# A change to a kernel

A Trainium2 kernel in raw Bass. Each change is traced through the code before it is run; then its result is given, and at the end why.

## The kernel

This version passes the check below. Parts that the changes do not touch are left out, as marked.

~~~python
from contextlib import ExitStack
import concourse.bass as bass
from concourse import mybir
from concourse.alu_op_type import AluOpType as ALU
ACT = mybir.ActivationFunctionType
AX = mybir.AxisListType
F32 = mybir.dt.float32
I32 = mybir.dt.int32
BF16 = mybir.dt.bfloat16
P = 128
C = 64
J = 4
F = J * C
TG = 8
GE = TG * P
SLOTS = 4
WINDOW = 80
EPS = 1e-5
WEIGHT_PARTS = (("w_lin", 2 * P), ("w_self", 2 * P), ("w_back", 2 * P), ("w_m1", P), ("w_m2", P), ("w_m3", P),
                ("w_m4", 2 * F), ("poly0", 5), ("poly1", 4), ("affine", 3))
WEIGHT_COLUMNS = sum(width for _name, width in WEIGHT_PARTS)
class Shapes:
    def __init__(self, nodes, edges):
# ... lines 24 to 26 left out
        self.half = self.pairs * P
        self.rows = 2 * self.half
        self.second = nodes - self.half
# ... lines 30 to 34 left out
def at_least(engine, semaphore, value):
    if isinstance(value, int) and value <= 0:
        return
    engine.wait_ge(semaphore, value)
def clear(engine, passed):
    engine.sem_inc(passed, 1)
def run_steps(engine, step, steps, extra):
    first = 2 * SLOTS
    last = steps - SLOTS
    for g in range(min(first, steps)):
        step(g // SLOTS, g % SLOTS)
    if last > first:
        with engine.Fori(first // SLOTS, last // SLOTS) as i:
            for u in range(SLOTS):
                step(i, u)
# ... lines 50 to 63 stand in the diff
def build(nc, x_cm, src_idx, dst_pt, dst_rows, first_dst, sh_in, rbf_in, w_up_dram, table_dram, out, sizes):
    sz = sizes
    G = sz.groups
    with ExitStack() as top:
        def sem(name):
            return top.enter_context(nc.semaphore(name))
        def keep(name, shape, dt=F32):
            return top.enter_context(nc.sbuf_tensor(name, shape, dt))
        up_dram = nc.dram_tensor("up_rows", (sz.rows, F), F32, kind="Internal").ap()
        sums_dram = nc.dram_tensor("message_sums", (sz.sum_rows, F), F32, kind="Internal").ap()
        identity = keep("identity", [P, P])
        fold_halves = keep("fold_halves", [P, P])
        x = keep("x", [P, J, sz.half])
        w_up = keep("w_up", [P, 2, P])
        table = keep("table", [P, WEIGHT_COLUMNS])
        at = 0
        parts = {}
        for name, width in WEIGHT_PARTS:
            parts[name] = table[:, at:at + width]
            at += width
        w_m4 = parts["w_m4"]
        zeros = keep("zeros", [P, F])
        eps_col = keep("eps_col", [P, 1])
# ... lines 87 to 95 left out
        with ExitStack() as ctx:
            def sb(name, shape, dt=F32):
                return ctx.enter_context(nc.sbuf_tensor(name, shape, dt))
# ... lines 99 to 104 left out
            x_ring = [sb(f"x_ring{s}", [P, J, CH * P]) for s in range(2)]
            rows_f = sb("rows_f", [P, G])
            far = sb("far", [P, 4])
            up_sb = [sb(f"up_sb{s}", [P, CH, 2, J, C]) for s in range(2)]
            up_ps = [[ctx.enter_context(nc.psum_tensor(f"up_ps{s}_{q}", [P, J, 2, C], F32))
# ... lines 110 to 125 left out
            def _(sp):
                sp.dma_start(w_up[:, :, :].rearrange("p v c -> p (v c)"), w_up_dram).then_inc(w_up_in, 16)
                def load(i, s):
                    k = 2 * i + s
                    at_least(sp, up_done, CH * (k - 1))
                    at_least(sp, x_kept, k - 1)
                    sp.dma_start(x_ring[s][:, :, :],
                                 x_cm[:, :, bass.ds(k * (CH * P), CH * P)]).then_inc(x_in[s], 16)
                load(0, 0)
                load(0, 1)
                sp.dma_start(dst_i[:, :], dst_pt).then_inc(dst_in, 16)
                sp.dma_start(base_i[:, :], first_dst.to_broadcast([P, G])).then_inc(dst_in, 16)
                sp.dma_start(table[:, :], table_dram).then_inc(table_in, 16)
                in_pairs(sp, load, chunks, 2)
                for s in range(2):
                    sp.wait_ge(up_out[s], 32 * ((chunks + 1 - s) // 2))
            @block.gpsimd
            def _(pool):
                nc.gpsimd.memset(identity[:, :], 0.0).then_inc(patterns, 1)
# ... lines 145 to 148 left out
                nc.gpsimd.affine_select(out=identity[:, :], in_=identity[:, :], compare_op=ALU.not_equal,
# ... lines 150 to 155 left out
            def _(act):
                def project(i, s):
                    k = 2 * i + s
                    at_least(act, up_out[s], 32 * i)
# ... lines 160 to 164 left out
                    for h in range(2):
                        act.dma_start(
                            up_dram[bass.ds(k * (CH * P) + h * sz.half, CH * P), :]
# ... lines 168 to 170 left out
                in_pairs(act, project, chunks)
            @block.vector
            def _(dve):
                nc.vector.memset(zeros[:, :], 0.0)
                nc.vector.memset(ones[:, :], 1.0)
                nc.vector.memset(eps_col[:, :], EPS).then_inc(dve_step, 1)
                def keep_nodes(i, s):
                    k = 2 * i + s
                    dve.wait_ge(x_in[s], 16 * (i + 1))
                    nc.vector.tensor_copy(x[:, :, bass.ds(k * (CH * P), CH * P)],
                                          x_ring[s][:, :, :]).then_inc(x_kept, 1)
                def patterns_and_fold():
# ... lines 183 to 185 left out
                    for h in range(2):
                        cols = slice(h * C, (h + 1) * C)
                        nc.vector.tensor_tensor(fold_halves[:, cols], identity[:, 0:C], identity[:, C:P], ALU.add)
                def relative_destinations():
                    dve.wait_ge(dst_in, 32)
                    nc.vector.tensor_copy(base_f[:, :], base_i[:, :]).then_inc(dve_step, 1)
                    nc.vector.tensor_tensor(rel[:, :].rearrange("p (g t) -> p g t", t=TG),
                                            dst_i[:, :].rearrange("p (g t) -> p g t", t=TG),
                                            base_i[:, :].unsqueeze(2).to_broadcast([P, G, TG]), ALU.subtract)
# ... lines 195 to 199 left out
                def find_misfits():
                    nc.vector.tensor_reduce(far[:, 0:1], rel[:, :], AX.X, ALU.max)
                    nc.vector.tensor_reduce(far[:, 1:2], rel[:, :], AX.X, ALU.min).then_inc(dve_step, 1)
# ... lines 203 to 207 left out
                def scale_dot_weights():
                    dve.wait_ge(table_in, 16)
                    for h in range(2):
                        dots = w_m4[:, h * F + 2 * C:h * F + 3 * C]
                        nc.vector.tensor_scalar(dots, dots, float(3.0 ** -0.5), None, ALU.mult).then_inc(dve_step, 1)
# ... lines 213 to 218 left out
                in_pairs(dve, keep_nodes, chunks, len(stages))
# ... lines 220 to 224 left out
            def _(pe):
                pe.wait_ge(w_up_in, 16)
                def project(i, s):
                    k = 2 * i + s
                    pe.wait_ge(x_in[s], 16 * (i + 1))
                    at_least(pe, copied, CH * (k - 1))
                    for q in range(CH):
                        for j in range(J):
                            last = nc.tensor.matmul(up_ps[s][q][:, j, :, :],
                                                    x_ring[s][:, j, q * P:(q + 1) * P],
                                                    w_up[:, min(j, 1), :], start=True, stop=True)
                        last.then_inc(up_done, 1)
                in_pairs(pe, project, chunks)
                pe.wait_ge(far_made, 1)
                nc.tensor.matmul(count_ps[:, :], ones[:, :], far[:, 0:1], start=True, stop=True).then_inc(counted, 1)
        for general in (False, True):
            edges(nc, sz, general, up_dram, sums_dram, src_idx, dst_rows, sh_in, rbf_in,
                  parts, zeros, zeroed, lane_row, lane_col, lower, rel, base_f, window_rows, misfit)
        node_phase(nc, sz, x, sums_dram, out, identity, fold_halves, parts, eps_col)
def edges(nc, sz, general, up_dram, sums_dram, src_idx, dst_rows, sh_in, rbf_in,
          parts, zeros, zeroed, lane_row, lane_col, lower, rel, base_f, window_rows, misfit):
    G = sz.groups
# ... lines 247 to 254 left out
    w_m1, w_m2, w_m3, w_m4 = parts["w_m1"][0:32, :], parts["w_m2"], parts["w_m3"], parts["w_m4"]
    with ExitStack() as ctx:
        def sb(name, shape, dt=F32):
            return ctx.enter_context(nc.sbuf_tensor(tag + name, shape, dt))
        def ps(name, shape):
            return ctx.enter_context(nc.psum_tensor(tag + name, shape, F32))
        def sem(name):
            return ctx.enter_context(nc.semaphore(tag + name))
        idx = [sb(f"idx{s}", [P, TG], I32) for s in range(SLOTS)]
        sh = [sb(f"sh{s}", [P, TG, 4]) for s in range(SLOTS)]
        rbf = [sb(f"rbf{s}", [32, 4 * P]) for s in range(SLOTS)]
        X = [sb(f"X{s}", [P, TG, C + F]) for s in range(SLOTS)]
# ... lines 267 to 269 left out
        scaled = [sb(f"scaled{s}", [P, TG, 2, C]) for s in range(2)]
        dots = [sb(f"dots{s}", [P, TG, 3, C]) for s in range(2)]
        dot01 = sb("dot01", [P, TG, C])
        part = sb("part", [P, TG, 5, C])
        msg = [sb(f"msg{s}", [P, TG, J, C]) for s in range(2)]
        hot = [sb(f"hot{s}", [P, TG, window]) for s in range(2)]
        sums = [sb(f"sums{s}", [window, F]) for s in range(2)]
# ... lines 277 to 280 left out
            before = sb("before", [P, TG, P], BF16)
# ... lines 282 to 286 left out
        tpw_ps = [ps(f"tpw_ps{b}", [P, 2, J, C]) for b in range(4)]
        sum_ps = [ps(f"sum_ps{b}", [window, F]) for b in range(2)]
        loaded = [sem(f"loaded{s}") for s in range(SLOTS)]
        gathered = [sem(f"gathered{s}") for s in range(SLOTS)]
        mm1, mm2, mm3 = sem("mm1"), sem("mm2"), sem("mm3")
# ... lines 292 to 297 stand in the diff
        hot_done = sem("hot_done")
        cross_done = sem("cross_done")
        own_done = sem("own_done")
        msg_done = sem("msg_done")
# ... lines 302 to 309 left out
        n_in = 4 if general else 3
        def chosen(engine):
            count = engine.value_load(misfit[0:1, 0:1], min_val=0, max_val=P)
            return engine.If(count > 0 if general else count < 1)
        @block.sync
        def _(sp):
            def step(i, u):
                g = SLOTS * i + u
                static = isinstance(g, int)
                if not (static and g >= G):
                    load(g, i, u)
                if static and g < SLOTS:
                    per = sz.sum_rows // P
                    part = slice(g * per // SLOTS, (g + 1) * per // SLOTS)
                    sp.dma_start(sums_dram.rearrange("(p r) f -> p r f", p=P)[:, part, :],
                                 zeros[:, :].unsqueeze(1).to_broadcast([P, part.stop - part.start, F]),
                                 ).then_inc(zeroed, 16)
                if not general and not (static and not 0 <= g - rows_lag < G):
                    at_least(sp, scattered, 16 * (g - rows_lag - SLOTS + 1))
                    sp.dma_start(sums_at[u][:, :],
                                 window_rows[0:window, bass.ds(g - rows_lag, 1)]).then_inc(rows_in[u], 16)
            def load(g, i, u):
                at_least(sp, msg_done, g - SLOTS + 1)
                sp.dma_start(idx[u][:, :], src_idx[bass.ds(g * P, P), :]).then_inc(loaded[u], 16)
                sp.dma_start(rbf[u][:, :], rbf_in[bass.ds(g * 32, 32), :]).then_inc(loaded[u], 16)
                sp.dma_start(sh[u][:, :, :].rearrange("p t k -> p (t k)"),
                             sh_in[bass.ds(g * P, P), :]).then_inc(loaded[u], 16)
                if general:
                    sp.dma_start(drow_i[u][:, :],
                                 dst_rows[bass.ds(g, 1), :].to_broadcast([P, GE])).then_inc(loaded[u], 16)
            with chosen(sp):
                run_steps(sp, step, G, 0 if general else rows_lag)
                sp.wait_ge(scattered, 16 * G * per_group)
        @block.gpsimd
        def _(pool):
            def step(i, u):
                g = SLOTS * i + u
                static = isinstance(g, int)
                if not (static and g >= G):
                    pool.wait_ge(loaded[u], 16 * n_in * (i + 1))
                    at_least(pool, msg_done, g - SLOTS + 1)
                    clear(pool, gathers_cleared)
                    for t in range(TG):
                        pool.indirect_dma_start(
                            out=X[u][:, t, C:C + F], out_offset=None, in_=up_dram[:, :],
                            in_offset=bass.IndirectOffsetOnAxis(ap=idx[u][:, t:t + 1], axis=0),
                        ).then_inc(gathered[u], 16)
                done = g - scatter_lag
                if static and not 0 <= done < G:
                    return
                before_i, before_u = slot_of(i, u, -scatter_lag)
                for t in range(per_group):
                    n = done * per_group + t
                    s = t % 2 if general else before_u % 2
                    at = sums_at[s if general else before_u]
# ... lines 365 to 367 left out
                    if static and n == 0:
                        pool.wait_ge(zeroed, 16 * SLOTS)
                    at_least(pool, scattered, 16 * n)
                    clear(pool, scatters_cleared)
                    pool.indirect_dma_start(
                        out=sums_dram[:, :],
                        out_offset=bass.IndirectOffsetOnAxis(ap=at[:, 0:1], axis=0),
                        in_=sums[s][:, :], in_offset=None, compute_op=ALU.add,
                    ).then_inc(scattered, 16)
            with chosen(pool):
                run_steps(pool, step, G, scatter_lag)
        @block.tensor
        def _(pe):
            def layer1(i, u):
                g = SLOTS * i + u
                pe.wait_ge(loaded[u], 16 * n_in * (i + 1))
                at_least(pe, act2, g)
# ... lines 385 to 394 left out
            def layer4(g, u, q):
                if q == 0:
                    pe.wait_ge(act3, g + 1)
                at_least(pe, part_done, 4 * g - 4 + q + 1)
                nc.tensor.matmul(tpw_ps[q][:, :, :, :], hid3[u % 2][:, q * P:(q + 1) * P],
                                 w_m4[:, :], start=True, stop=True).then_inc(mm4, 1)
            def reduce_group(g, u):
                pe.wait_ge(hot_done, g + 1)
                pe.wait_ge(msg_done, g + 1)
                if not general:
                    at_least(pe, sums_out, g - 1)
                for t in range(TG):
                    n = g * TG + t
                    if general:
                        at_least(pe, sums_out, 2 * (n - 1))
# ... lines 410 to 417 left out
            def step(i, u):
                g = SLOTS * i + u
                static = isinstance(g, int)
                ni, nu = slot_of(i, u, 1)
                ahead = not (static and g + 1 >= G)
                here = not (static and g >= G)
                if ahead:
# ... lines 425 to 428 left out
                if ahead:
# ... lines 430 to 433 left out
                if ahead:
                    layer3(ni, nu)
                if not (static and g < reduce_lag):
                    reduce_group(g - reduce_lag, (u - reduce_lag) % SLOTS)
            with chosen(pe):
# ... lines 439 to 441 left out
                run_steps(pe, step, G, reduce_lag)
        @block.scalar
        def _(act):
# ... lines 445 to 451 left out
            def scale_weights(g, u, q):
                if q == 0:
                    at_least(act, own_done, 2 * (g - 1))
                act.wait_ge(mm4, 4 * g + q + 1)
                for h in range(2):
                    t = q + 4 * h
                    done = nc.scalar.activation(scaled[u % 2][:, t, :, :], tpw_ps[q][:, h, 0:2, :],
                                                ACT.Copy, scale=sh[u][:, t, 0:1])
                done.then_inc(scaled_done, 1)
            def dot_products(i, u, tiles):
                g = SLOTS * i + u
                if tiles[0] == 0:
                    act.wait_ge(loaded[u], 16 * n_in * (i + 1))
                    act.wait_ge(gathered[u], 16 * TG * (i + 1))
                    at_least(act, u_done, g - 1)
                for t in tiles:
                    for k in range(3):
                        done = nc.scalar.activation(dots[u % 2][:, t, k, :],
                                                    X[u][:, t, (2 + k) * C:(3 + k) * C],
                                                    ACT.Copy, scale=sh[u][:, t, k + 1:k + 2])
                if tiles[-1] == TG - 1:
                    done.then_inc(dots_done, 1)
            def copy_sums(g, u):
                for t in range(per_group):
# ... lines 476 to 478 left out
                    at_least(act, scattered, 16 * (n - 1))
# ... lines 480 to 482 left out
            def step(i, u):
                g = SLOTS * i + u
                static = isinstance(g, int)
                ni, nu = slot_of(i, u, 1)
                ahead = not (static and g + 1 >= G)
                here = not (static and g >= G)
                if static and g < 2:
# ... lines 490 to 496 left out
                    dot_products(ni, nu, range(TG))
                    return
                if ahead:
                    silu(0, ni, nu)
                    dot_products(ni, nu, (0,))
# ... lines 502 to 504 left out
                if ahead:
                    dot_products(ni, nu, (1,))
# ... lines 507 to 509 left out
                if ahead:
                    dot_products(ni, nu, (2,))
                if here:
                    scale_weights(g, u, 3)
                if ahead:
                    silu(2, ni, nu)
                    dot_products(ni, nu, range(3, TG))
                if not (static and not 0 <= g - copy_lag < G):
                    copy_sums(g - copy_lag, (u - copy_lag) % SLOTS)
            with chosen(act):
# ... lines 520 to 526 stand in the diff
            def make_hot(g, i, u):
                if general:
                    dve.wait_ge(loaded[u], 16 * n_in * (i + 1))
                at_least(dve, summed, per_group * (g - 1))
                here = rel[:, bass.ds(g * TG, TG)].unsqueeze(2).to_broadcast([P, TG, window])
                if general:
                    nc.vector.tensor_tensor(drow_f[:, :, :], drow_i[u][:, :].rearrange("p (t e) -> p t e", t=TG),
                                            base_f[:, bass.ds(g, 1)].unsqueeze(2).to_broadcast([P, TG, P]),
# ... lines 535 to 537 left out
                else:
                    lanes = lane_row[:, 0:window].unsqueeze(1).to_broadcast([P, TG, window])
                nc.vector.tensor_tensor(hot[u % 2][:, :, :], lanes, here, ALU.is_equal).then_inc(hot_done, 1)
            def rank(g, u):
                at_least(dve, sums_out, 2 * TG * (g - 1))
                dve.wait_ge(hot_done, g + 1)
                nc.vector.tensor_tensor(before[:, :, :], hot[u % 2][:, :, :],
                                        lower[:, :].unsqueeze(1).to_broadcast([P, TG, P]), ALU.mult)
                nc.vector.tensor_tensor(dst[:, :], rel[:, bass.ds(g * TG, TG)],
                                        base_f[:, bass.ds(g, 1)].to_broadcast([P, TG]),
                                        ALU.add).then_inc(rank_step, 1)
                dve.wait_ge(rank_step, 4 * g + 2)
                nc.vector.tensor_reduce(earlier[:, :], before[:, :, :], AX.X, ALU.max)
                nc.vector.tensor_scalar(spare[:, :], dst[:, :], -1.0,
                                        float(sz.dump), ALU.mult, ALU.add).then_inc(rank_step, 1)
                dve.wait_ge(rank_step, 4 * g + 3)
                nc.vector.tensor_scalar(earlier[:, :], earlier[:, :], 0.0, None, ALU.is_gt)
                nc.vector.tensor_scalar(spare[:, :], spare[:, :], lane_col[:, 0:1], None,
                                        ALU.add).then_inc(rank_step, 1)
                dve.wait_ge(rank_step, 4 * g + 4)
                nc.vector.tensor_tensor(spare[:, :], spare[:, :], earlier[:, :], ALU.mult).then_inc(cross_done, 1)
# ... lines 559 to 565 stand in the diff
                dve.wait_ge(dot01_done, g + 1)
                nc.vector.tensor_tensor(X[u][:, :, 0:C], dot01[:, :, :], dots[u % 2][:, :, 2, :],
                                        ALU.add).then_inc(u_done, 1)
            def step(i, u):
                g = SLOTS * i + u
                static = isinstance(g, int)
                if static and g >= G:
                    return
                ahead = not (static and g + 1 >= G)
                nu = (u + 1) % SLOTS
                crosses = 2 * g + 2 if general else g + 1
                x = X[u]
                dve.wait_ge(u_done, g + 1)
                at_least(dve, msg_done, g)
                for q in range(4):
                    dve.wait_ge(scaled_done, 4 * g + q + 1)
                    nc.vector.tensor_tensor(
                        part[:, q::4, 0::4, :], tpw_ps[q][:, :, 2:4, :],
                        x[:, q::4, 0:2 * C].rearrange("p t (b c) -> p t b c", b=2), ALU.mult,
# ... lines 585 to 588 left out
                at_least(dve, summed, per_group * (g - 1))
                nc.vector.tensor_tensor(msg[u % 2][:, :, 0, :], scaled[u % 2][:, :, 0, :],
                                        x[:, :, C:2 * C], ALU.mult).then_inc(own_done, 1)
                nc.vector.tensor_tensor(msg[u % 2][:, :, 1:4, :],
                                        scaled[u % 2][:, :, 1:2, :].to_broadcast([P, TG, 3, C]),
                                        x[:, :, 2 * C:5 * C].rearrange("p t (k c) -> p t k c", k=3),
                                        ALU.mult).then_inc(own_done, 1)
                dve.wait_ge(part_done, 4 * g + 4)
                nc.vector.tensor_tensor(part[:, :, 1:4, :], part[:, :, 4:5, :].to_broadcast([P, TG, 3, C]),
                                        sh[u][:, :, 1:4].unsqueeze(3).to_broadcast([P, TG, 3, C]),
                                        ALU.mult).then_inc(cross_done, 1)
                if ahead:
# ... lines 601 to 603 left out
                nc.vector.tensor_tensor(msg[u % 2][:, :, :, :], msg[u % 2][:, :, :, :],
                                        part[:, :, 0:4, :], ALU.add).then_inc(msg_done, 1)
                if ahead:
                    sum_last(g + 1, nu)
# ... lines 608 to 618 stand in the diff
    with ExitStack() as ctx:
        def sb(name, shape, dt=F32):
            return ctx.enter_context(nc.sbuf_tensor("node_" + name, shape, dt))
        def ps(name, shape):
            return ctx.enter_context(nc.psum_tensor("node_" + name, shape, F32))
        def sem(name):
            return ctx.enter_context(nc.semaphore("node_" + name))
        o = sb("o", [P, J, sz.half])
        squares = sb("squares", [P, 3, sz.half])
        rows = [sb(f"rows{s}", [P, J, 2, C]) for s in range(2)]
        msg_t = [sb(f"msg_t{s}", [P, J, P]) for s in range(2)]
        a = [sb(f"a{s}", [P, J, P]) for s in range(2)]
        a_sq = [sb(f"a_sq{s}", [P, 3, P]) for s in range(2)]
        b = [sb(f"b{s}", [P, J, P]) for s in range(2)]
# ... lines 633 to 638 stand in the diff
        o_ps = [ps(f"o_ps{s}", [P, J, P]) for s in range(2)]
        stat_ps = ps("stat_ps", [P, 6])
        total = sb("total", [P, 6])
        mean = sb("mean", [P, 2])
        power = sb("power", [P, 2])
# ... lines 644 to 656 stand in the diff
        sq_done, vv_done, acc1_done = sem("sq_done"), sem("vv_done"), sem("acc1_done")
        poly_step, b_done = sem("poly_step"), sem("b_done")
        o0_step = sem("o0_step")
        o_done, o_out = sem("o_done"), sem("o_out")
# ... lines 661 to 664 left out
        z_done, z_turned = sem("z_done"), sem("z_turned")
        bn_step, mv_done, sd_done = sem("bn_step"), sem("mv_done"), sem("sd_done")
        rs_done, nb_done = sem("rs_done"), sem("nb_done")
        moments_cleared = sem("moments_cleared")
        y_done = sem("y_done")
        y_out = [sem(f"y_out{s}") for s in range(2)]
        def features(row, bank, h):
            cols = slice(h * C, (h + 1) * C)
            return ((row[:, 0:C], bank[:, 0, cols]),
                    (row[:, C:F].rearrange("p (c k) -> p k c", k=3), bank[:, 1:4, cols]))
        block = ctx.enter_context(nc.Block())
        @block.sync
        def _(sp):
            def load(i, s):
                n = 2 * i + s
                at_least(sp, turned, n - 1)
                for h in range(2):
                    sp.dma_start(rows[s][:, :, h, :],
                                 sums_dram[bass.ds(n * P + h * sz.half, P), :].rearrange("p (j c) -> p j c", j=J)).then_inc(rows_in[s], 16)
            load(0, 0)
            load(0, 1)
            for n in (2, 3):
                load(n // 2, n % 2)
            with sp.Fori(2, N // 2) as i:
# ... lines 689 to 704 stand in the diff
                pool.wait_ge(sq_done, n + 1)
                at_least(pool, b_done, 2 * (n - 1))
                nc.gpsimd.tensor_tensor(vv[s][:, :], a_sq[s][:, 0, :], a_sq[s][:, 1, :], ALU.add).then_inc(vv_done, 1)
                pool.wait_ge(vv_done, 2 * n + 1)
# ... lines 709 to 722 stand in the diff
            def turn(i, s):
                n = 2 * i + s
                pe.wait_ge(rows_in[s], 32 * (i + 1))
                at_least(pe, turned_out, n - 1)
                for j in range(J):
                    last = nc.tensor.transpose(tr_ps[s][:, j, :], rows[s][:, j, :, :], identity[:, :])
                last.then_inc(turned, 1)
            def linear(n, s):
                pe.wait_ge(turned_out, n + 1)
                at_least(pe, a_out, 2 * (n - 1))
                nc.tensor.matmul(a_ps[s][:, 0, :], w_lin[:, 0, :], msg_t[s][:, 0, :], start=True, stop=True)
                nc.tensor.matmul(a_ps[s][:, 1:4, :], w_lin[:, 1, :], msg_t[s][:, 1:4, :],
                                 start=True, stop=True).then_inc(a_done, 1)
            def back(n, s):
                at_least(pe, o_out, n - 1)
                here = x[:, :, bass.ds(n * P, P)]
                nc.tensor.matmul(o_ps[s][:, 0, :], w_self[:, 0, :], here[:, 0, :], start=True, stop=False)
                pe.wait_ge(b_done, 2 * n + 2)
                nc.tensor.matmul(o_ps[s][:, 0, :], w_back[:, 0, :], b[s][:, 0, :], start=False, stop=True)
                nc.tensor.matmul(o_ps[s][:, 1:4, :], w_self[:, 1, :], here[:, 1:4, :], start=True, stop=False)
                nc.tensor.matmul(o_ps[s][:, 1:4, :], w_back[:, 1, :], b[s][:, 1:4, :],
                                 start=False, stop=True).then_inc(o_done, 1)
            def forward(i, s):
# ... lines 746 to 758 stand in the diff
            pe.wait_ge(squares_done, 4)
            pe.wait_ge(third_done, 2)
# ... lines 761 to 773 stand in the diff
                act.wait_ge(turned, n + 1)
                at_least(act, a_done, n - 1)
                nc.scalar.activation(msg_t[s][:, :, :], tr_ps[s][:, :, :], ACT.Copy).then_inc(turned_out, 1)
            def a_copy(n, s):
                act.wait_ge(a_done, n + 1)
                at_least(act, b_done, 2 * (n - 1))
                nc.scalar.activation(a_sq[s][:, :, :], a_ps[s][:, 1:4, :], ACT.Square).then_inc(sq_done, 1)
                nc.scalar.activation(acc1[s][:, :], a_ps[s][:, 0, :], ACT.Identity, bias=poly1[:, 1:2],
                                     scale=poly1[:, 2:3]).then_inc(a_out, 1)
                nc.scalar.activation(a[s][:, :, :], a_ps[s][:, :, :], ACT.Copy).then_inc(a_out, 1)
            def forward(i, s):
# ... lines 785 to 798 stand in the diff
                                 accum_out=total[:, 3:4]).then_inc(squares_done, 1)
            act.wait_ge(mean_done, 1)
            nc.scalar.activation(squares[:, 0, 0:sz.second], o[:, 0, 0:sz.second], ACT.Square,
                                 bias=mean[:, 1:2], accum_out=total[:, 1:2]).then_inc(squares_done, 1)
            rest = slice(sz.second, sz.half)
            nc.scalar.activation(squares[0:C, 0, rest], o[0:C, 0, rest], ACT.Square,
                                 bias=mean[0:C, 1:2], accum_out=total[0:C, 2:3]).then_inc(squares_done, 1)
            act.wait_ge(squares_done, 1)
            nc.scalar.activation(squares[:, 1, :], o[:, 2, :], ACT.Square,
                                 accum_out=total[:, 4:5]).then_inc(squares_done, 1)
# ... lines 809 to 825 stand in the diff
                n = 2 * i + s
                a0 = a[s][:, 0, :]
                acc0_s, acc1_s, vv_s = acc0[s][:, :], acc1[s][:, :], vv[s][:, :]
                dve.wait_ge(a_out, 2 * n + 2)
                nc.vector.tensor_scalar(acc0_s, a0, poly0[:, 3:4], poly0[:, 1:2], ALU.mult, ALU.add).then_inc(poly_step, 1)
                nc.vector.tensor_tensor(acc1_s, acc1_s, a0, ALU.mult).then_inc(poly_step, 1)
                dve.wait_ge(poly_step, 5 * n + 1)
                nc.vector.tensor_tensor(acc0_s, acc0_s, a0, ALU.mult).then_inc(poly_step, 1)
                dve.wait_ge(poly_step, 5 * n + 2)
                dve.wait_ge(vv_done, 2 * n + 2)
                nc.vector.scalar_tensor_tensor(out=acc1_s, in0=vv_s, scalar=poly1[:, 3:4], in1=acc1_s,
                                               op0=ALU.mult, op1=ALU.add).then_inc(acc1_done, 1)
                dve.wait_ge(poly_step, 5 * n + 3)
                nc.vector.scalar_tensor_tensor(out=acc0_s, in0=vv_s, scalar=poly0[:, 4:5], in1=acc0_s,
                                               op0=ALU.mult, op1=ALU.add).then_inc(poly_step, 1)
                dve.wait_ge(acc1_done, n + 1)
                at_least(dve, o_done, n - 1)
                nc.vector.scalar_tensor_tensor(out=b[s][:, 1:4, :],
                                               in0=acc1_s.unsqueeze(1).to_broadcast([P, 3, P]),
                                               scalar=poly1[:, 0:1], in1=a[s][:, 1:4, :],
                                               op0=ALU.add, op1=ALU.mult).then_inc(b_done, 1)
                dve.wait_ge(poly_step, 5 * n + 4)
                nc.vector.scalar_tensor_tensor(out=acc0_s, in0=acc0_s, scalar=poly0[:, 0:1], in1=a0,
                                               op0=ALU.add, op1=ALU.mult).then_inc(poly_step, 1)
                dve.wait_ge(poly_step, 5 * n + 5)
                nc.vector.scalar_tensor_tensor(out=b[s][:, 0, :], in0=vv_s, scalar=poly0[:, 2:3], in1=acc0_s,
                                               op0=ALU.mult, op1=ALU.add).then_inc(b_done, 1)
            in_pairs(dve, contract, N)
            nodes = float(sz.nodes)
            nc.vector.memset(total[C:P, 2:3], 0.0).then_inc(third_done, 1)
            dve.wait_ge(o0_step, N + 1)
            nc.vector.tensor_reduce(total[:, 0:1], o0_sum[:, :], AX.X, ALU.add).then_inc(total0, 1)
            dve.wait_ge(folded, 1)
            nc.vector.tensor_scalar(mean[:, 0:1], stat_ps[:, 0:1], 1.0 / nodes, None, ALU.mult)
            nc.vector.tensor_scalar(mean[:, 1:2], stat_ps[:, 0:1], -1.0 / nodes, None, ALU.mult).then_inc(mean_done, 1)
            dve.wait_ge(o_out, N)
            nc.vector.scalar_tensor_tensor(out=squares[:, 2, :], in0=o[:, 3, :], scalar=1.0, in1=o[:, 3, :],
                                           op0=ALU.mult, op1=ALU.mult,
                                           accum_out=total[:, 5:6]).then_inc(third_done, 1)
            dve.wait_ge(folded, 2)
            nc.vector.tensor_reduce(power[:, 0:1], stat_ps[:, 1:3], AX.X, ALU.add)
            nc.vector.tensor_reduce(power[:, 1:2], stat_ps[:, 3:6], AX.X, ALU.add).then_inc(stat_step, 1)
            dve.wait_ge(stat_step, 1)
            nc.vector.tensor_scalar(power[:, 0:1], power[:, 0:1], 1.0 / nodes, None, ALU.mult).then_inc(power_done, 1)
            nc.vector.tensor_scalar(power[:, 1:2], power[:, 1:2], 1.0 / (3 * nodes), None, ALU.mult).then_inc(power_done, 1)
            dve.wait_ge(root_done, 1)
            nc.vector.reciprocal(gain[:, 0:2], root[:, :]).then_inc(gain_step, 1)
            dve.wait_ge(gain_step, 1)
            nc.vector.tensor_tensor(gain[:, 2:3], gain[:, 0:1], affine[:, 0:1], ALU.mult)
            nc.vector.tensor_tensor(gain[:, 3:4], gain[:, 1:2], affine[:, 2:3], ALU.mult).then_inc(gain_step, 1)
            dve.wait_ge(gain_step, 2)
            nc.vector.tensor_tensor(shift[:, 0:1], mean[:, 1:2], gain[:, 2:3], ALU.mult).then_inc(gain_step, 1)
            dve.wait_ge(gain_step, 3)
            nc.vector.tensor_tensor(shift[:, 1:2], shift[:, 0:1], affine[:, 1:2], ALU.add).then_inc(gain_step, 1)
# ... lines 880 to 918 stand in the diff
        both = np.zeros((2 * m.shape[0], 2 * m.shape[1]), m.dtype)
        both[:m.shape[0], :m.shape[1]] = m
        both[m.shape[0]:, m.shape[1]:] = m
        return both
    def scalar_vector(name):
        return np.concatenate([two_blocks(w[name + "0"]), two_blocks(w[name + "1"])], axis=1)
    m4 = np.concatenate([w["M4"][:, part * C:(part + 1) * C] for part in (0, 2, 3, 1)], axis=1)
    affine = np.stack([w["gamma0"], w["beta0"], w["gamma1"]], axis=1)
    parts = {
# ... lines 928 to 932 left out
    return scalar_vector("W_up"), np.concatenate([parts[name] for name, _width in WEIGHT_PARTS], axis=1)
def kernel(x, src, dst, edge_attr_16, edge_attr_4, **layer):
# ... lines 935 to 937 left out
    x, src, dst, rbf, sh = (np.asarray(v) for v in (x, src, dst, edge_attr_16, edge_attr_4))
    sz = Shapes(x.shape[0], src.shape[0])
    more = sz.padded_edges - sz.edges
    xp = np.pad(x, ((0, sz.rows - sz.nodes), (0, 0)))
    comps = np.concatenate([xp[:, None, :C], xp[:, C:].reshape(sz.rows, C, 3).transpose(0, 2, 1)], axis=1)
    x_cm = comps.reshape(2, sz.half, J, C).transpose(0, 3, 2, 1).reshape(P, J, sz.half)
    src_p = np.pad(src, (0, more), mode="edge").reshape(sz.groups, TG, P)
    dst_p = np.pad(dst, (0, more), mode="edge").reshape(sz.groups, TG, P)
    sh_p = np.pad(sh, ((0, more), (0, 0))).reshape(sz.groups, TG, P, 4)
# ... lines 947 to 962 left out
    out = nc.dram_tensor("out_dram", (sz.rows, F), F32, kind="ExternalOutput").ap()
# ... lines 964 to 967 left out
~~~

## The check

Each version is built for the chip and then run in the instruction-level simulator with its race detector on. The run must end, and the outputs must be finite and agree with the reference within bounds. A version can fail by a data race, a semaphore race, a deadlock, NaN or inf, wrong values, a read of memory that it has not written, or a refusal by the build. The simulator fills memory that was never written with NaN and refuses most reads of bytes that still belong to an earlier tile. The race detector takes semaphore waits and drains, with what follows from them, as order. Queue order serves between TensorE's matmuls and transposes, except in the row-tile case below; on another engine it does not order a compute instruction's write after an earlier compute instruction's read, whatever the distance. It also counts as data races, when nothing orders them, two engines on one PSUM bank and 32-partition quadrant, reads included; two matmuls from different row tiles of one tiling mode into one bank and quadrant; and two Pool instructions in which different Q7 cores both read or both write the same 16 partitions, the cores being counted from each operand's start partition. A wait on an engine's compute instruction covers its earlier compute instructions. Most reads of SBUF or PSUM bytes last written under another tensor's name are refused, padding included.

## Change 1, to the kernel above

~~~diff
--- before.py
+++ after.py
@@ -50,14 +50,14 @@
     for g in range(max(last, first), steps + extra):
         step(g // SLOTS, g % SLOTS)
 def in_pairs(engine, step, count, begin=0):
-    bodies = count // 2
+    last = count // 2 - 2
     for n in range(begin, min(4, count)):
         step(n // 2, n % 2)
-    if bodies > 3:
-        with engine.Fori(2, bodies - 1) as i:
+    if last > 2:
+        with engine.Fori(2, last) as i:
             for s in range(2):
                 step(i, s)
-    for n in range(max(4, 2 * (bodies - 1)), count):
+    for n in range(max(4, 2 * last), count):
         step(n // 2, n % 2)
 def slot_of(i, u, ahead=0):
     return i + (u + ahead) // SLOTS, (u + ahead) % SLOTS
@@ -292,6 +292,7 @@
         act1, act2, act3 = sem("act1"), sem("act2"), sem("act3")
         mm4 = sem("mm4")
         scaled_done = sem("scaled_done")
+        first_dots_done = sem("first_dots_done")
         dots_done = sem("dots_done")
         dot01_done, u_done = sem("dot01_done"), sem("u_done")
         part_done = sem("part_done")
@@ -520,7 +521,6 @@
                 silu(0, 0, 0)
                 silu(1, 0, 0)
                 silu(2, 0, 0)
-                dot_products(0, 0, range(TG))
                 run_steps(act, step, G, copy_lag)
         @block.vector
         def _(dve):
@@ -559,7 +559,10 @@
                 dve.wait_ge(cross_done, 2 * g + 1)
                 nc.vector.tensor_tensor(rows_i[u % 2][:, :], spare[:, :], dst[:, :], ALU.add)
             def sum_first(g, u):
-                dve.wait_ge(dots_done, g + 1)
+                if isinstance(g, int) and g == 0:
+                    dve.wait_ge(first_dots_done, 1)
+                else:
+                    dve.wait_ge(dots_done, g)
                 nc.vector.tensor_tensor(dot01[:, :, :], dots[u % 2][:, :, 0, :], dots[u % 2][:, :, 1, :],
                                         ALU.add).then_inc(dot01_done, 1)
             def sum_last(g, u):
@@ -608,11 +611,18 @@
                 if not general:
                     make_hot(g, i, u)
             with chosen(dve):
+                dve.wait_ge(loaded[0], 16 * n_in)
+                dve.wait_ge(gathered[0], 16 * TG)
+                nc.vector.tensor_tensor(dots[0][:, :, :, :],
+                                        X[0][:, :, 2 * C:5 * C].rearrange("p t (k c) -> p t k c", k=3),
+                                        sh[0][:, :, 1:4].unsqueeze(3).to_broadcast([P, TG, 3, C]),
+                                        ALU.mult).then_inc(first_dots_done, 1)
                 sum_first(0, 0)
                 sum_last(0, 0)
                 run_steps(dve, step, G, 0)
 def node_phase(nc, sz, x, sums_dram, out, identity, fold_halves, parts, eps_col):
     N = sz.pairs
+    Q = 2
     w_lin, w_self, w_back = (parts[name].rearrange("p (v c) -> p v c", v=2)
                              for name in ("w_lin", "w_self", "w_back"))
     poly0, poly1, affine = parts["poly0"], parts["poly1"], parts["affine"]
@@ -633,6 +643,7 @@
         vv = [sb(f"vv{s}", [P, P]) for s in range(2)]
         acc0 = [sb(f"acc0{s}", [P, P]) for s in range(2)]
         acc1 = [sb(f"acc1{s}", [P, P]) for s in range(2)]
+        unused = sb("unused", [P, 1])
         o0_sum = sb("o0_sum", [P, P])
         tr_ps = [ps(f"tr_ps{s}", [P, J, P]) for s in range(2)]
         a_ps = [ps(f"a_ps{s}", [P, J, P]) for s in range(2)]
@@ -644,13 +655,14 @@
         root = sb("root", [P, 2])
         gain = sb("gain", [P, 4])
         shift = sb("shift", [P, 2])
-        z = [sb(f"z{s}", [P, J, P]) for s in range(2)]
-        bn = [sb(f"bn{s}", [P, 2, 6]) for s in range(2)]
-        mv = [sb(f"mv{s}", [P, 2, 2]) for s in range(2)]
-        sd = [sb(f"sd{s}", [P, 2]) for s in range(2)]
-        rs = [sb(f"rs{s}", [P, 2]) for s in range(2)]
-        nb = [sb(f"nb{s}", [P, 2]) for s in range(2)]
-        y = [sb(f"y{s}", [P, 2, F]) for s in range(2)]
+        z = [sb(f"z{s}", [P, J, Q * P]) for s in range(2)]
+        bn = [sb(f"bn{s}", [P, Q, 2, 6]) for s in range(2)]
+        mv = [sb(f"mv{s}", [P, Q, 2, 2]) for s in range(2)]
+        sd = [sb(f"sd{s}", [P, Q, 2]) for s in range(2)]
+        rs = [sb(f"rs{s}", [P, Q, 2]) for s in range(2)]
+        nb = [sb(f"nb{s}", [P, Q, 2]) for s in range(2)]
+        y = [sb(f"y{s}", [P, Q, 2, F]) for s in range(2)]
+        z_ps = [[tr_ps[s], o_ps[s]] for s in range(2)]
         rows_in = [sem(f"rows_in{s}") for s in range(2)]
         turned, turned_out = sem("turned"), sem("turned_out")
         a_done, a_out = sem("a_done"), sem("a_out")
@@ -689,16 +701,14 @@
                 for s in range(2):
                     load(i, s)
             def store(i, s):
-                n = 2 * i + s
-                sp.wait_ge(y_done, n + 1)
+                m = 2 * i + s
+                sp.wait_ge(y_done, Q * (m + 1))
                 for h in range(2):
-                    sp.dma_start(out[bass.ds(n * P + h * sz.half, P), :],
-                                 y[s][:, h, :]).then_inc(y_out[s], 16)
-            with sp.Fori(0, N // 2) as i:
-                for s in range(2):
-                    store(i, s)
+                    sp.dma_start(out[bass.ds(m * (Q * P) + h * sz.half, Q * P), :].rearrange("(q p) f -> p q f", p=P),
+                                 y[s][:, :, h, :]).then_inc(y_out[s], 16)
+            in_pairs(sp, store, N // Q)
             for s in range(2):
-                sp.wait_ge(y_out[s], 32 * (N // 2))
+                sp.wait_ge(y_out[s], 32 * ((N // Q + 1 - s) // 2))
         @block.gpsimd
         def _(pool):
             def squared_length(n, s):
@@ -709,14 +719,15 @@
                 nc.gpsimd.tensor_tensor(vv[s][:, :], vv[s][:, :], a_sq[s][:, 2, :], ALU.add).then_inc(vv_done, 1)
             def forward(i, s):
                 n = 2 * i + s
-                if not (isinstance(n, int) and n + 1 >= N):
-                    squared_length(n + 1, 1 - s)
+                if not (isinstance(n, int) and n + 2 >= N):
+                    squared_length(n + 2, s)
                 pool.wait_ge(o_out, n + 1)
                 pool.wait_ge(o0_step, n + 1)
                 nc.gpsimd.tensor_tensor(o0_sum[:, :], o0_sum[:, :], o[:, 0, bass.ds(n * P, P)],
                                         ALU.add).then_inc(o0_step, 1)
             nc.gpsimd.memset(o0_sum[:, :], 0.0).then_inc(o0_step, 1)
             squared_length(0, 0)
+            squared_length(1, 1)
             in_pairs(pool, forward, N)
         @block.tensor
         def _(pe):
@@ -746,13 +757,15 @@
                 n = 2 * i + s
                 static = isinstance(n, int)
                 if not (static and n + 2 >= N):
-                    turn(i + 1, s)
-                if not (static and n + 1 >= N):
-                    linear(n + 1, 1 - s)
+                    linear(n + 2, s)
+                if not (static and n + 3 >= N):
+                    turn(i + 1 + s, 1 - s)
                 back(n, s)
             turn(0, 0)
             turn(0, 1)
             linear(0, 0)
+            turn(1, 0)
+            linear(1, 1)
             in_pairs(pe, forward, N)
             pe.wait_ge(total0, 1)
             nc.tensor.matmul(stat_ps[:, 0:1], fold_halves[:, :], total[:, 0:1], start=True, stop=True).then_inc(folded, 1)
@@ -761,13 +774,15 @@
             pe.wait_ge(mean_done, 1)
             nc.tensor.matmul(stat_ps[:, 1:6], fold_halves[:, :], total[:, 1:6], start=True, stop=True).then_inc(folded, 1)
             def turn_back(i, s):
-                n = 2 * i + s
-                pe.wait_ge(z_done, 2 * n + 2)
-                at_least(pe, y_done, n - 1)
-                for j in range(J):
-                    last = nc.tensor.transpose(tr_ps[s][:, j, :], z[s][:, j, :], identity[:, :])
-                last.then_inc(z_turned, 1)
-            in_pairs(pe, turn_back, N)
+                m = 2 * i + s
+                pe.wait_ge(z_done, 2 * m + 2)
+                for q in range(Q):
+                    at_least(pe, y_done, Q * (m - 2) + q + 1)
+                    for j in range(J):
+                        last = nc.tensor.transpose(z_ps[s][q][:, j, :], z[s][:, j, q * P:(q + 1) * P],
+                                                   identity[:, :])
+                    last.then_inc(z_turned, 1)
+            in_pairs(pe, turn_back, N // Q)
         @block.scalar
         def _(act):
             def turn_copy(n, s):
@@ -785,14 +800,17 @@
                 n = 2 * i + s
                 static = isinstance(n, int)
                 if not (static and n + 2 >= N):
-                    turn_copy(n + 2, s)
-                if not (static and n + 1 >= N):
-                    a_copy(n + 1, 1 - s)
+                    a_copy(n + 2, s)
+                if not (static and n + 3 >= N):
+                    turn_copy(n + 3, 1 - s)
                 act.wait_ge(o_done, n + 1)
                 nc.scalar.activation(o[:, :, bass.ds(n * P, P)], o_ps[s][:, :, :], ACT.Copy).then_inc(o_out, 1)
+            nc.scalar.activation(unused[:, :], eps_col[:, 0:1], ACT.Sqrt)
             turn_copy(0, 0)
             turn_copy(1, 1)
             a_copy(0, 0)
+            turn_copy(2, 0)
+            a_copy(1, 1)
             in_pairs(act, forward, N)
             act.wait_ge(o_out, N)
             nc.scalar.activation(squares[:, 1, :], o[:, 1, :], ACT.Square,
@@ -809,17 +827,18 @@
             act.wait_ge(power_done, 2)
             nc.scalar.activation(root[:, :], power[:, :], ACT.Sqrt, bias=eps_col[:, 0:1]).then_inc(root_done, 1)
             def finish(i, s):
-                n = 2 * i + s
-                act.wait_ge(mv_done, 2 * n + 2)
-                nc.scalar.activation(sd[s][:, :], mv[s][:, :, 1], ACT.Sqrt, bias=eps_col[:, 0:1]).then_inc(sd_done, 1)
-                act.wait_ge(nb_done, n + 1)
+                m = 2 * i + s
+                act.wait_ge(mv_done, 2 * Q * (m + 1))
+                nc.scalar.activation(sd[s][:, :, :], mv[s][:, :, :, 1], ACT.Sqrt, bias=eps_col[:, 0:1]).then_inc(sd_done, 1)
+                act.wait_ge(nb_done, m + 1)
                 at_least(act, y_out[s], 32 * i)
-                for h in range(2):
-                    for to, frm in features(y[s][:, h, :], tr_ps[s], h):
-                        last = nc.scalar.activation(to, frm, ACT.Identity, bias=nb[s][:, h:h + 1],
-                                                    scale=rs[s][:, h:h + 1])
-                last.then_inc(y_done, 1)
-            in_pairs(act, finish, N)
+                for q in range(Q):
+                    for h in range(2):
+                        for to, frm in features(y[s][:, q, h, :], z_ps[s][q], h):
+                            last = nc.scalar.activation(to, frm, ACT.Identity, bias=nb[s][:, q, h:h + 1],
+                                                        scale=rs[s][:, q, h:h + 1])
+                    last.then_inc(y_done, 1)
+            in_pairs(act, finish, N // Q)
         @block.vector
         def _(dve):
             def contract(i, s):
@@ -880,39 +899,44 @@
             dve.wait_ge(gain_step, 4)
             nc.vector.tensor_scalar(x[:, 0, :], x[:, 0, :], shift[:, 1:2], None, ALU.add).then_inc(gain_step, 1)
             dve.wait_ge(gain_step, 5)
-            def residual(n, s):
-                at_least(dve, z_turned, n - 1)
-                at = bass.ds(n * P, P)
-                for j, k, g in ((0, 1, 2), (1, 4, 3)):
+            def residual(m, s, parts):
+                at_least(dve, z_turned, Q * (m - 1))
+                at = bass.ds(m * (Q * P), Q * P)
+                for j, k, g in parts:
                     nc.vector.scalar_tensor_tensor(out=z[s][:, j:k, :], in0=o[:, j:k, at], scalar=gain[:, g:g + 1],
                                                    in1=x[:, j:k, at], op0=ALU.mult, op1=ALU.add).then_inc(z_done, 1)
-            def moments(n, s):
-                dve.wait_ge(z_turned, n + 1)
-                at_least(dve, sd_done, n - 1)
-                for h in range(2):
-                    nc.vector.bn_stats(bn[s][:, h, :], tr_ps[s][:, :, h * C:(h + 1) * C]).then_inc(bn_step, 1)
-                for h in range(2):
-                    dve.wait_ge(bn_step, 2 * n + h + 1)
-                    clear(dve, moments_cleared)
-                    nc.vector.bn_aggr(mv[s][:, h, :], bn[s][:, h, :]).then_inc(mv_done, 1)
-            def finish(n, s):
-                dve.wait_ge(sd_done, n + 1)
-                at_least(dve, y_done, n - 1)
-                nc.vector.reciprocal(rs[s][:, :], sd[s][:, :]).then_inc(rs_done, 1)
-                dve.wait_ge(rs_done, n + 1)
-                nc.vector.scalar_tensor_tensor(out=nb[s][:, :], in0=mv[s][:, :, 0], scalar=-1.0, in1=rs[s][:, :],
-                                               op0=ALU.mult, op1=ALU.mult).then_inc(nb_done, 1)
+            scalar_part, vector_part = (0, 1, 2), (1, 4, 3)
+            def moments(m, s):
+                at_least(dve, sd_done, m - 1)
+                for q in range(Q):
+                    dve.wait_ge(z_turned, Q * m + q + 1)
+                    for h in range(2):
+                        nc.vector.bn_stats(bn[s][:, q, h, :],
+                                           z_ps[s][q][:, :, h * C:(h + 1) * C]).then_inc(bn_step, 1)
+                for q in range(Q):
+                    for h in range(2):
+                        dve.wait_ge(bn_step, 2 * Q * m + 2 * q + h + 1)
+                        clear(dve, moments_cleared)
+                        nc.vector.bn_aggr(mv[s][:, q, h, :], bn[s][:, q, h, :]).then_inc(mv_done, 1)
+            def finish(m, s):
+                dve.wait_ge(sd_done, m + 1)
+                at_least(dve, y_done, Q * (m - 1))
+                nc.vector.reciprocal(rs[s][:, :, :], sd[s][:, :, :]).then_inc(rs_done, 1)
+                dve.wait_ge(rs_done, m + 1)
+                nc.vector.scalar_tensor_tensor(out=nb[s][:, :, :], in0=mv[s][:, :, :, 0], scalar=-1.0,
+                                               in1=rs[s][:, :, :], op0=ALU.mult, op1=ALU.mult).then_inc(nb_done, 1)
             def step(i, s):
-                n = 2 * i + s
-                static = isinstance(n, int)
-                residual(n, s)
-                if not (static and n < 1):
-                    moments(n - 1, 1 - s)
-                    finish(n - 1, 1 - s)
-            in_pairs(dve, step, N)
-            dve.wait_ge(z_turned, N)
-            moments(N - 1, 1)
-            finish(N - 1, 1)
+                m = 2 * i + s
+                ahead = not (isinstance(m, int) and m + 2 >= N // Q)
+                moments(m, s)
+                if ahead:
+                    residual(m + 2, s, [scalar_part])
+                finish(m, s)
+                if ahead:
+                    residual(m + 2, s, [vector_part])
+            residual(0, 0, [scalar_part, vector_part])
+            residual(1, 1, [scalar_part, vector_part])
+            in_pairs(dve, step, N // Q)
 def lay_out_weights(w):
     import numpy as np
     def two_blocks(m):
~~~

### Trace

1. Hunks in diff order.
- `in_pairs`: the loop covers i in [2, count//2-2) instead of [2, count//2-1); the tail is longer.
- Edge phase: new semaphore `first_dots_done`; ACT loses `dot_products(0, 0, range(TG))`; `sum_first` waits for `first_dots_done` 1 or `dots_done` g; DVE writes `dots[0]` from `X[0]` and `sh[0]`.
- Node tensors: Q=2; `unused`; `z`, `bn`, `mv`, `sd`, `rs`, `nb`, `y` widened; `z_ps[s]` = `tr_ps[s]`, `o_ps[s]`.
- SP `store` in 256-row blocks; Pool runs squared lengths two ahead; PE and ACT run linear/a_copy two ahead and turn/turn_copy three ahead; PE, ACT and DVE final stages work on blocks m.

2. Does `in_pairs` visit each n once? For count 20, last = 8: static 0..3, loop i=2..7 gives 4..15, tail 16..19. Count 9: last = 2, no loop, tail 4..8. Count 11: last = 3, loop 4,5, tail 6..10. The largest n in a loop is 2*last-1, at most count-5, so lookaheads of 2 and 3 stay in range. Each index appears once.

3. First dots. ACT read `X[u][:, t, (2 + k) * C:(3 + k) * C]` scaled by `sh[..., k+1]`; DVE multiplies columns 2C:5C, viewed k c, by `sh[0][:, :, 1:4]`, so the values match. Shapes are [P,8,3,64] on each side, the broadcast form already used for `part`. Both inputs start at partition 0, so the hazard of two different quadrants does not arise.

4. Do the removed ACT waits matter? It had waited for `loaded[0]` and `gathered[0]`. DVE now waits for 16*n_in and 128. `scale_weights(0)` reads `sh[0]` on ACT after `mm4`; PE `layer1` waited for `loaded[0]` before that chain. Refill of slot 0 for group 4 needs `msg_done` 1, which is later on DVE. Neither wait can meet increments of group 4.

5. Count of `dots_done`: groups 1..g give g increments, and `sum_first` waits for g. Group 1 waits for 1. ACT overwrites `dots[0]` for group 2 after `u_done` 1; `sum_last(0)` increments that after reading, and it waited for `dot01_done` 1. DVE's own read of `dots[0]` waits for `first_dots_done` 1. Printed lines contain no other waiter; lines 601 to 603 are left out, so the lookahead call itself is unseen.

6. PE forward(n): `linear(n+2)`, `turn(n+3)`, `back(n)`. Index of `turn(i + 1 + s, 1 - s)`: s=0 gives 2i+3 slot 1; s=1 gives 2(i+2) = n+3, slot 0. Prologue on PE: turn 0, 1, linear 0, turn 2, linear 1. ACT: turn_copy 0, 1, a_copy 0, turn_copy 2, a_copy 1. Turn 2 needs `turned_out` 1; turn_copy 2 needs `turned` 3 and `a_done` 1. Every needed item precedes it.

7. Is there a cycle at a middle n=10? PE linear(12) needs `turned_out` 13 (turn_copy 12 in ACT forward 9) and `a_out` 22 (a_copy 10, in ACT forward 8). ACT forward 9 first runs a_copy(11), needing `b_done` 20, contract(9). That needs `o_done` 8 (back 7), `a_out` 20 and vv of tile 9 from Pool forward 7. ACT forward 10: a_copy(12) needs `a_done` 13 and `b_done` 22, contract(10), which needs `o_done` 9 and the vv made in Pool forward 8. PE back(10) then needs `b_done` 22 and `o_out` 9. The chain always goes to lower n. The last trips N-2, N-1 run only `back` and the output copy; N-3 runs linear(N-1), and turn(N-1) ran at N-4. The order terminates.

8. Reuse in that pipeline. `tr_ps` for n+3 waits for `turned_out` n+2, which covers tile n+1. `msg_t` waits for `a_done` n+2, tile n+1. `a_ps` waits for `a_out` 2(n+1), tile n. `a`, `a_sq`, `acc1` wait for `b_done` 2(n+1), tile n, whose contract waited for `vv_done`. Pool writes `vv[s]` after the same `b_done` value. `acc0` is rewritten after `a_out`, which rests on `b_done`.

9. Early Sqrt: reads `eps_col`, written in an earlier block, as `identity` and `x` are. DVE's memset increments `dve_step`; is anything on ACT ordered after it? By transitivity, ACT in the edge phase consumes DVE progress (`u_done`, `own_done`) issued after that memset. `unused` is never read. Function and [P,1] shape are legal.

10. PSUM: `tr_ps`, `a_ps`, `o_ps` at 2048 bytes each make six banks, with `stat_ps` seven; aliases add none. First `z_ps[s][1]` write hits `o_ps[s]`: PE waits for `z_done` 2, and DVE waited for `o_out` N before `residual`. Later, block m, half q waits for `y_done` 2(m-2)+q+1: m=2 gives 1 for q=0, 2 for q=1, exactly the ACT reads of that bank. DVE's `bn_stats` of that bank precede through `nb_done`. No two engines meet in a bank there.

11. DVE counts at m=5: `z_turned` 11 and 12; `bn_step` 21..24 with four per block; ACT waits for `mv_done` 24. `residual(7)` waits for `z_turned` 12, freeing `z[1]`. PE waits for `z_done` 12 for m=5, with two per block. The prologue supplies blocks 0 and 1, steps 0.. supply m+2, and the last two supply none.

12. Can small buffers be overwritten early by DVE itself? `mv[s]` is read by `finish(m-2)` on DVE and rewritten in `moments(m)`. `sd_done` m-1 covers ACT's read only. The `z_turned` wait rests on `y_done`, hence on ACT's wait for `nb_done` m-1, so the DVE read is ordered. `bn[s]` follows from `sd_done` m-1 through `mv_done`. `rs`, `nb` wait for `y_done` 2(m-1). ACT's rewrite of `sd[s]` follows `mv_done` of block m, later than `rs_done` m-1.

13. Store: row m*256 + h*half + q*128 + p matches `z` column q*128+p. `y[s]` is rewritten after `y_out[s]` 32*i, both DMAs of each earlier block in the slot; final waits are 32*((N/2+1-s)//2), right for an odd block count too. N must be even, as the old `Fori(0, N // 2)` with `moments(N - 1, 1)` required.

14. Space: `z` and `y` grow by 4096 bytes each per partition, others by about 200. The total depends on `sz.half`, set by input sizes not printed; no sum can be formed. A build refusal remains a small open risk.

15. Weighing: no fault was found. The riskiest new access is PE writing `o_ps` as a transpose target beside ACT and DVE readers; `at_least(pe, y_done, Q * (m - 2) + q + 1)` closes it, with `dve.wait_ge(o_out, N)` for the first use. The forecast is that the version will pass.

Verdict before the run: it passes the check (chance of passing: 90 in 100).

### Result

The version passed the check.

## Why change 1 passed

A near version deadlocked:

~~~text
DeadlockException: Deadlock detected!
simulate(): machine quiescent with 17 timeline(s) still parked — deadlock:
  core 0 I-7864: parked on SemWait { wait: SyncWait { sync_type: semaphore, id: 216, ant_name: Some("node_y_done"), wait_mode: sem_ge_imm, wait_value: Some(2), wait_reg: None }, receive_overhead_ns: 0 }
  core 0 I-8021: parked on SemWait { wait: SyncWait { sync_type: semaphore, id: 198, ant_name: Some("node_o_out"), wait_mode: sem_ge_reg, wait_value: None, wait_reg: Some("Pool_tmp_7992") }, receive_overhead_ns: 8 }
[cut]
~~~

From that version to this one:

~~~diff
--- before.py
+++ after.py
@@ -51,12 +51,12 @@
         step(g // SLOTS, g % SLOTS)
 def in_pairs(engine, step, count, begin=0):
-    bodies = count // 2
+    last = count // 2 - 2
     for n in range(begin, min(4, count)):
         step(n // 2, n % 2)
-    if bodies > 3:
-        with engine.Fori(2, bodies - 1) as i:
+    if last > 2:
+        with engine.Fori(2, last) as i:
             for s in range(2):
                 step(i, s)
-    for n in range(max(4, 2 * (bodies - 1)), count):
+    for n in range(max(4, 2 * last), count):
         step(n // 2, n % 2)
 def slot_of(i, u, ahead=0):
~~~

The tightest place is the register-valued loop trip, where `if not (static and n + 3 >= N)` cannot skip anything because `n` is not an int. The code decides the case: each value that `Fori` takes must keep its lookahead inside the tile count.

With `last = count // 2 - 2` and `engine.Fori(2, last)`, the largest looped n is 2*(N//2) - 5, which is N-5 for even N. PE then turns tile N-2, and the static tail drops turn(N).

The near version's `engine.Fori(2, bodies - 1)` reaches n = N-3. There `turn(i + 1 + s, 1 - s)` is turn(N//2, 0), which waits for `rows_in[0]` at 32*(N//2 + 1). SP loads only N//2 tiles into that slot, giving 32*(N//2). PE therefore stops before back(N-3), and ACT stops at `turn_copy(n + 3, 1 - s)`.

The message fits. Pool's register wait on `node_o_out` is likely the one for N-2 in that trip, and the `node_y_done` wait for 2 is likely SP's first store. The printed part of the message does not show PE's wait, so the first link comes from the code.

The trace in hindsight. The forecast was right. Step 2 decided it: "The largest n in a loop is 2*last-1, at most count-5, so lookaheads of 2 and 3 stay in range." Step 7 confirms the end: turn(N-1) runs at N-4, and N-3 runs only linear(N-1). Step 15 ranked the transpose into `o_ps` as riskiest and did not mention the loop bound again, though the near version fails there. Step 5 noted that lines 601 to 603, which hold the lookahead call, are left out. The pass settles step 14's doubt about space for this build and, for the simulator, the order of accesses to the reused PSUM banks. Behaviour on a chip was not run.

To carry over. When a software pipeline looks one tile further ahead, check the largest register-valued trip of each shared loop helper against that distance, since guards that need an int index do nothing inside the loop.
